# Placement of the second half's transpose and split items in the static plan of the pairwise-interaction kernel

A Trainium2 kernel in raw Bass, reviewed for correctness before it was run.

## The reference

~~~python
import numpy as np
import jax
import jax.numpy as jnp
def _softmax(x, axis=-1):
    return jax.nn.softmax(x, axis=axis)
def _gelu(x):
    return jax.nn.gelu(x, approximate=True)
def _silu(x):
    return jax.nn.silu(x)
def _sigmoid(x):
    return jax.nn.sigmoid(x)
def _layernorm(x, axis=-1, eps=1e-05):
    m = jnp.mean(x, axis=axis, keepdims=True)
    v = jnp.var(x, axis=axis, keepdims=True)
    return (x - m) / jnp.sqrt(v + eps)
def _scatter_add(tgt, idx, src, axis=0):
    return tgt.at[idx].add(src)
def _segment_sum(src, seg, n):
    return jax.ops.segment_sum(src, seg, n)
kernel_name = 'mk_dlrm_tower_d1_rec_r8_09a21f'
def setup_inputs(seed: int=0):
    np.random.seed(seed)
    _w = jnp.asarray
    def _rec_inputs():
        import jax
        import jax.numpy as jnp
        _tk = jax.random.key(seed)
        dense_ctx = jax.random.normal(jax.random.fold_in(_tk, 190), (1024, 16), jnp.float32)
        ids = jnp.stack([jax.random.randint(jax.random.fold_in(_tk, 200 + f), (1024,), 0, v, jnp.int32) for f, v in enumerate([1000, 1000, 12500, 1250, 125000, 125000, 1000, 1250, 125000, 1000, 12500, 12500, 1000, 1250, 1250, 1250, 12500, 12500, 1250, 1000, 1250, 12500, 12500, 1000, 1250, 1250, 12500, 1000, 1000, 1000, 1000, 1000])], axis=1)
        tbl_0 = 0.05 * jax.random.normal(jax.random.fold_in(_tk, 500 + 0), (1000, 64), jnp.float32)
        tbl_1 = 0.05 * jax.random.normal(jax.random.fold_in(_tk, 500 + 1), (1000, 64), jnp.float32)
        tbl_2 = 0.05 * jax.random.normal(jax.random.fold_in(_tk, 500 + 2), (12500, 64), jnp.float32)
        tbl_3 = 0.05 * jax.random.normal(jax.random.fold_in(_tk, 500 + 3), (1250, 64), jnp.float32)
        tbl_4 = 0.05 * jax.random.normal(jax.random.fold_in(_tk, 500 + 4), (125000, 64), jnp.float32)
        tbl_5 = 0.05 * jax.random.normal(jax.random.fold_in(_tk, 500 + 5), (125000, 64), jnp.float32)
        tbl_6 = 0.05 * jax.random.normal(jax.random.fold_in(_tk, 500 + 6), (1000, 64), jnp.float32)
        tbl_7 = 0.05 * jax.random.normal(jax.random.fold_in(_tk, 500 + 7), (1250, 64), jnp.float32)
        tbl_8 = 0.05 * jax.random.normal(jax.random.fold_in(_tk, 500 + 8), (125000, 64), jnp.float32)
        tbl_9 = 0.05 * jax.random.normal(jax.random.fold_in(_tk, 500 + 9), (1000, 64), jnp.float32)
        tbl_10 = 0.05 * jax.random.normal(jax.random.fold_in(_tk, 500 + 10), (12500, 64), jnp.float32)
        tbl_11 = 0.05 * jax.random.normal(jax.random.fold_in(_tk, 500 + 11), (12500, 64), jnp.float32)
        tbl_12 = 0.05 * jax.random.normal(jax.random.fold_in(_tk, 500 + 12), (1000, 64), jnp.float32)
        tbl_13 = 0.05 * jax.random.normal(jax.random.fold_in(_tk, 500 + 13), (1250, 64), jnp.float32)
        tbl_14 = 0.05 * jax.random.normal(jax.random.fold_in(_tk, 500 + 14), (1250, 64), jnp.float32)
        tbl_15 = 0.05 * jax.random.normal(jax.random.fold_in(_tk, 500 + 15), (1250, 64), jnp.float32)
        tbl_16 = 0.05 * jax.random.normal(jax.random.fold_in(_tk, 500 + 16), (12500, 64), jnp.float32)
        tbl_17 = 0.05 * jax.random.normal(jax.random.fold_in(_tk, 500 + 17), (12500, 64), jnp.float32)
        tbl_18 = 0.05 * jax.random.normal(jax.random.fold_in(_tk, 500 + 18), (1250, 64), jnp.float32)
        tbl_19 = 0.05 * jax.random.normal(jax.random.fold_in(_tk, 500 + 19), (1000, 64), jnp.float32)
        tbl_20 = 0.05 * jax.random.normal(jax.random.fold_in(_tk, 500 + 20), (1250, 64), jnp.float32)
        tbl_21 = 0.05 * jax.random.normal(jax.random.fold_in(_tk, 500 + 21), (12500, 64), jnp.float32)
        tbl_22 = 0.05 * jax.random.normal(jax.random.fold_in(_tk, 500 + 22), (12500, 64), jnp.float32)
        tbl_23 = 0.05 * jax.random.normal(jax.random.fold_in(_tk, 500 + 23), (1000, 64), jnp.float32)
        tbl_24 = 0.05 * jax.random.normal(jax.random.fold_in(_tk, 500 + 24), (1250, 64), jnp.float32)
        tbl_25 = 0.05 * jax.random.normal(jax.random.fold_in(_tk, 500 + 25), (1250, 64), jnp.float32)
        tbl_26 = 0.05 * jax.random.normal(jax.random.fold_in(_tk, 500 + 26), (12500, 64), jnp.float32)
        tbl_27 = 0.05 * jax.random.normal(jax.random.fold_in(_tk, 500 + 27), (1000, 64), jnp.float32)
        tbl_28 = 0.05 * jax.random.normal(jax.random.fold_in(_tk, 500 + 28), (1000, 64), jnp.float32)
        tbl_29 = 0.05 * jax.random.normal(jax.random.fold_in(_tk, 500 + 29), (1000, 64), jnp.float32)
        tbl_30 = 0.05 * jax.random.normal(jax.random.fold_in(_tk, 500 + 30), (1000, 64), jnp.float32)
        tbl_31 = 0.05 * jax.random.normal(jax.random.fold_in(_tk, 500 + 31), (1000, 64), jnp.float32)
        _rk = jax.random.fold_in(_tk, 7)
        W_top1 = 0.0441942 * jax.random.normal(jax.random.fold_in(_tk, 801), (512, 512), jnp.float32)
        W_top2 = 0.0441942 * jax.random.normal(jax.random.fold_in(_tk, 802), (512, 256), jnp.float32)
        W_top3 = 0.0625 * jax.random.normal(jax.random.fold_in(_tk, 803), (256, 1), jnp.float32)
        b_top1 = jnp.zeros((512,), jnp.float32)
        b_top2 = jnp.zeros((256,), jnp.float32)
        return (dense_ctx, ids, tbl_0, tbl_1, tbl_2, tbl_3, tbl_4, tbl_5, tbl_6, tbl_7, tbl_8, tbl_9, tbl_10, tbl_11, tbl_12, tbl_13, tbl_14, tbl_15, tbl_16, tbl_17, tbl_18, tbl_19, tbl_20, tbl_21, tbl_22, tbl_23, tbl_24, tbl_25, tbl_26, tbl_27, tbl_28, tbl_29, tbl_30, tbl_31, W_top1, b_top1, W_top2, b_top2, W_top3)
    dense_ctx, ids, tbl_0, tbl_1, tbl_2, tbl_3, tbl_4, tbl_5, tbl_6, tbl_7, tbl_8, tbl_9, tbl_10, tbl_11, tbl_12, tbl_13, tbl_14, tbl_15, tbl_16, tbl_17, tbl_18, tbl_19, tbl_20, tbl_21, tbl_22, tbl_23, tbl_24, tbl_25, tbl_26, tbl_27, tbl_28, tbl_29, tbl_30, tbl_31, W_top1, b_top1, W_top2, b_top2, W_top3 = _rec_inputs()
    def _L0_rec_setup():
        import jax, jax.numpy as jnp
        import numpy as np
        key = jax.random.key(seed)
        k1, k2 = jax.random.split(key)
        B, F, D = (512, 32, 64)
        P = F * (F - 1) // 2
        x = jax.random.normal(k1, (B, F, D), dtype=jnp.float32)
        W = jax.random.normal(k2, (P, D, D), dtype=jnp.float32) * (1.0 / np.sqrt(D))
        return {'x': x, 'W': W}
    _L0_rec_all = _L0_rec_setup()
    _L0_rec_in = {k: v for k, v in _L0_rec_all.items() if k in ('W',)}
    del _L0_rec_all
    return {'dense_ctx': dense_ctx, 'ids': ids, 'tbl_0': tbl_0, 'tbl_1': tbl_1, 'tbl_2': tbl_2, 'tbl_3': tbl_3, 'tbl_4': tbl_4, 'tbl_5': tbl_5, 'tbl_6': tbl_6, 'tbl_7': tbl_7, 'tbl_8': tbl_8, 'tbl_9': tbl_9, 'tbl_10': tbl_10, 'tbl_11': tbl_11, 'tbl_12': tbl_12, 'tbl_13': tbl_13, 'tbl_14': tbl_14, 'tbl_15': tbl_15, 'tbl_16': tbl_16, 'tbl_17': tbl_17, 'tbl_18': tbl_18, 'tbl_19': tbl_19, 'tbl_20': tbl_20, 'tbl_21': tbl_21, 'tbl_22': tbl_22, 'tbl_23': tbl_23, 'tbl_24': tbl_24, 'tbl_25': tbl_25, 'tbl_26': tbl_26, 'tbl_27': tbl_27, 'tbl_28': tbl_28, 'tbl_29': tbl_29, 'tbl_30': tbl_30, 'tbl_31': tbl_31, 'W_top1': W_top1, 'b_top1': b_top1, 'W_top2': W_top2, 'b_top2': b_top2, 'W_top3': W_top3, 'L0_rec_W': _L0_rec_in['W']}
def reference(dense_ctx, ids, tbl_0, tbl_1, tbl_2, tbl_3, tbl_4, tbl_5, tbl_6, tbl_7, tbl_8, tbl_9, tbl_10, tbl_11, tbl_12, tbl_13, tbl_14, tbl_15, tbl_16, tbl_17, tbl_18, tbl_19, tbl_20, tbl_21, tbl_22, tbl_23, tbl_24, tbl_25, tbl_26, tbl_27, tbl_28, tbl_29, tbl_30, tbl_31, W_top1, b_top1, W_top2, b_top2, W_top3, L0_rec_W):
    import jax
    import jax.numpy as jnp
    def _L0_rec_ref(x, W):
        import jax, jax.numpy as jnp
        import numpy as np
        F = x.shape[1]
        idx_i, idx_j = np.triu_indices(F, k=1)
        xi = x[:, idx_i, :]
        xj = x[:, idx_j, :]
        left = jnp.einsum('bpd,pde->bpe', xi, W)
        out = jnp.sum(left * xj, axis=-1)
        return out
    e = jnp.stack([tbl_0[ids[:, 0]], tbl_1[ids[:, 1]], tbl_2[ids[:, 2]], tbl_3[ids[:, 3]], tbl_4[ids[:, 4]], tbl_5[ids[:, 5]], tbl_6[ids[:, 6]], tbl_7[ids[:, 7]], tbl_8[ids[:, 8]], tbl_9[ids[:, 9]], tbl_10[ids[:, 10]], tbl_11[ids[:, 11]], tbl_12[ids[:, 12]], tbl_13[ids[:, 13]], tbl_14[ids[:, 14]], tbl_15[ids[:, 15]], tbl_16[ids[:, 16]], tbl_17[ids[:, 17]], tbl_18[ids[:, 18]], tbl_19[ids[:, 19]], tbl_20[ids[:, 20]], tbl_21[ids[:, 21]], tbl_22[ids[:, 22]], tbl_23[ids[:, 23]], tbl_24[ids[:, 24]], tbl_25[ids[:, 25]], tbl_26[ids[:, 26]], tbl_27[ids[:, 27]], tbl_28[ids[:, 28]], tbl_29[ids[:, 29]], tbl_30[ids[:, 30]], tbl_31[ids[:, 31]]], axis=1)
    z = _L0_rec_ref(e, L0_rec_W)
    z = z.reshape(z.shape[0], -1)
    h = jnp.concatenate([z, dense_ctx], axis=1)
    h = jnp.maximum(h @ W_top1 + b_top1, 0.0)
    h = jnp.maximum(h @ W_top2 + b_top2, 0.0)
    y = h @ W_top3
    return y
_drawn_inputs = setup_inputs
def setup_inputs(seed=0):
    import zlib
    import numpy as np
    out = dict(_drawn_inputs(seed))
    spreads = {'b_top1': (0.0, 0.1), 'b_top2': (0.0, 0.1)}
    factors = {}
    for name, (base, spread) in spreads.items():
        noise = np.random.default_rng([zlib.crc32(name.encode()), seed]).standard_normal(out[name].shape)
        drawn = base * np.exp(spread * noise) if base else spread * noise
        out[name] = jnp.asarray(drawn.astype(out[name].dtype))
    for name, factor in factors.items():
        out[name] = (out[name] * factor).astype(out[name].dtype)
    return out
~~~

## The kernel before

This version deadlocked:

~~~text
DeadlockException: Deadlock detected!
simulate(): machine quiescent with 37 timeline(s) still parked — deadlock:
  core 0 I-124: parked on SemWait { wait: SyncWait { sync_type: semaphore, id: 127, ant_name: Some("w_lo_by_pool"), wait_mode: sem_ge_imm, wait_value: Some(56), wait_reg: None }, receive_overhead_ns: 0 }
  core 0 I-1750: parked on SemWait { wait: SyncWait { sync_type: semaphore, id: 128, ant_name: Some("projected"), wait_mode: sem_ge_imm, wait_value: Some(120), wait_reg: None }, receive_overhead_ns: 11 }
  core 0 I-2748: parked on SemWait { wait: SyncWait { sync_type: semaphore, id: 118, ant_name: Some("transposed"), wait_mode: sem_ge_imm, wait_value: Some(20), wait_reg: None }, receive_overhead_ns: 4 }
  core 0 I-4235: parked on DeviceAcquire { device: Engine { engine: PE, component: WAIT_STAGE }, role: OTHER, parts: DeviceParts { mask: 65535, mode: 0 } }
  core 0 I-4235: parked on SemWait { wait: SyncWait { sync_type: semaphore, id: 123, ant_name: Some("x_hi_doubled"), wait_mode: sem_ge_imm, wait_value: Some(34), wait_reg: None }, receive_overhead_ns: 29 }
  core 0 I-4236: parked on DeviceAcquire { device: Engine { engine: PE, component: WAIT_STAGE }, role: OTHER, parts: DeviceParts { mask: 65535, mode: 0 } }
  core 0 I-4237: parked on DeviceAcquire { device: Engine { engine: PE, component: WAIT_STAGE }, role: OTHER, parts: DeviceParts { mask: 65535, mode: 0 } }
[cut]
~~~

~~~python
from contextlib import ExitStack
import numpy as np
import concourse.bass as bass
from concourse import mybir
ALU = mybir.AluOpType
ACT = mybir.ActivationFunctionType
F32 = mybir.dt.float32
F32R = mybir.dt.float32r
P = 128
B = 1024
F = 32
D = 64
FP = F // 2
HB = 512
HALVES = B // HB
BT = HB // P
NPAIR = F * (F - 1) // 2
NCTX = 16
STEPS = FP * HALVES
UNITS = 2 * NPAIR // 4 + FP // 2
CHUNK = 64
CHUNKS = UNITS // CHUNK
H1, H2 = 512, 256
RING = 3
REDUCE_LAG = 2
REDUCE_BATCH = 2
PRODS = REDUCE_LAG + REDUCE_BATCH
RAW = 2
WSLOTS = 4
GATHERS = 6
X_RING = 4
X_SLOTS = FP + 4
RESIDENT = 6
PIECE = 8
POOL_SPLITS = 8
def first_pair(i):
    return sum(F - 1 - a for a in range(i))
def step_of(g):
    return g // FP, FP - 1 - g % FP
def resident(g):
    return g % FP < RESIDENT
def fields_to_split(g):
    h, m = step_of(g)
    return [i for i in (2 * m + 1, 2 * m) if i < F - 1 and not (h and resident(g))]
def pieces_of_field(i):
    pairs = F - 1 - i
    return [(a, min(PIECE, pairs - a)) for a in range(0, pairs, PIECE)]
def groups_of_step(m):
    return [m] + list(range(FP - 1, m, -1))
def row_fields():
    rows = []
    for g in range(FP):
        m = step_of(g)[1]
        for k in groups_of_step(m):
            if k == m:
                rows.append((NPAIR + m, first_pair(2 * m)))
            else:
                for i in (2 * m, 2 * m + 1):
                    a = first_pair(i) + 2 * k - i - 1
                    rows.append((a, a + 1))
    return rows
def z_row(u):
    return 32 * (u % 4) + 2 * (u % CHUNK // 4)
def w1_rows():
    index = np.zeros((P, CHUNKS), np.int32)
    for u, (a, b) in enumerate(row_fields()):
        index[z_row(u), u // CHUNK] = a
        index[z_row(u) + 1, u // CHUNK] = b
    return index
def make_plan():
    groups, pieces, prepare = [], [], []
    units = 0
    for g in range(STEPS):
        for k in groups_of_step(step_of(g)[1]):
            groups.append((g, k, units))
            units += 1 if k == step_of(g)[1] else 2
        mine = []
        for i in fields_to_split(g):
            for a, n in pieces_of_field(i):
                mine.append(("split_w", len(pieces)))
                pieces.append((g, i, a, n))
        prepare.append((mine, [("transpose", g), ("split_x", (g, 0)), ("split_x", (g, 1))]))
    first = [next(G for G, x in enumerate(groups) if x[0] == g) for g in range(STEPS)] + [len(groups)]
    before = [[] for _ in groups]
    for g in range(STEPS):
        w, x = prepare[g]
        if g == 0:
            before[0] += w + x
            continue
        begin, end = first[g - 1], first[g]
        if g > FP // 2:
            end -= 2
        at = min(end, begin + 1) if g <= FP else max(first[g - X_RING + 1], end - 16)
        for n, piece in enumerate(w):
            spot = begin + n * (end - begin) // len(w)
            before[spot].append(piece)
        before[at] += x[:1]
        before[min(end, at + 3)] += x[1:2]
        before[min(end, at + 4)] += x[2:]
    plan, done, diagonal = [("context", h) for h in range(HALVES)], 0, -1
    def reduce_up_to(n):
        nonlocal done
        while done < n:
            plan.append(("reduce", done))
            done += 1
    for G, (g, k, u) in enumerate(groups):
        h, m = step_of(g)
        if k == m:
            reduce_up_to(diagonal + 1)
            diagonal = G
            if h and g % FP in (2, 3, 4):
                reduce_up_to(first[FP])
                plan.append((f"layer{g % FP - 1}", 0))
        plan += before[G]
        plan.append(("project", G))
        if G + 1 - done >= REDUCE_LAG + REDUCE_BATCH:
            reduce_up_to(done + REDUCE_BATCH)
    reduce_up_to(len(groups))
    plan += [(f"layer{n}", HALVES - 1) for n in (1, 2, 3)]
    return plan, groups, pieces
def dlrm_tower(nc, dense_ctx, ids, tables, W, W1, b1, W2, b2, W3, w1_index, out):
    plan, groups, pieces = make_plan()
    last_of_chunk = {}
    for G, (g, k, u) in enumerate(groups):
        n = 1 if k == step_of(g)[1] else 2
        for x in range(u, u + n):
            if x % CHUNK == CHUNK - 1:
                last_of_chunk[G] = x // CHUNK
    ctx = ExitStack()
    with ctx:
        def sb(name, shape, dt=F32):
            return ctx.enter_context(nc.sbuf_tensor(name, shape, dt))
        def sem(name):
            return ctx.enter_context(nc.semaphore(name))
        ids_sb = sb("ids_sb", [P, HALVES * BT, F], mybir.dt.int32)
        w1_index_sb = sb("w1_index_sb", [P, CHUNKS], mybir.dt.int32)
        context_rows = sb("context_rows", [P, HALVES * BT, NCTX])
        gathered = sb("gathered", [P, GATHERS, BT, 2, D])
        raw_w = sb("raw_w", [D, RAW, F - 1, D])
        w_split = sb("w_split", [P, WSLOTS, F, D], F32R)
        w_resident = sb("w_resident", [P, 2 * RESIDENT ** 2, D], F32R)
        x_hi = sb("x_hi", [P, X_RING, 2, HB], F32R)
        x_lo = sb("x_lo", [P, X_RING, 2, HB], F32R)
        X = sb("X", [P, X_SLOTS, HB])
        products = sb("products", [P, PRODS, 2, HB])
        diagonal = sb("diagonal", [P, HALVES, HB])
        ident = sb("ident", [P, P])
        ones_window = sb("ones_window", [P, 62])
        diag_window = sb("diag_window", [P, FP, 62])
        z = sb("z", [P, CHUNKS, HB])
        h1 = sb("h1", [P, H1 // P, HB])
        h2 = sb("h2", [P, H2 // P, HB])
        w1_sb = sb("w1_sb", [P, CHUNKS, H1])
        w2_sb = sb("w2_sb", [P, H1 // P, H2])
        w3_sb = sb("w3_sb", [P, H2 // P])
        b1_sb = sb("b1_sb", [P, H1 // P])
        b2_sb = sb("b2_sb", [P, H2 // P])
        y = h1[0:1, 0, :]
        left = ctx.enter_context(nc.psum_tensor("left", [P, RING, 2, HB], F32))
        xT = ctx.enter_context(nc.psum_tensor("xT", [P, HB], F32))
        z_sum = ctx.enter_context(nc.psum_tensor("z_sum", [P, HB], F32))
        ids_loaded = sem("ids_loaded")
        index_loaded = sem("index_loaded")
        context_loaded = sem("context_loaded")
        w1_loaded = sem("w1_loaded")
        mlp_loaded = sem("mlp_loaded")
        raw_loaded = [sem(f"raw_loaded{r}") for r in range(RAW)]
        rows_gathered = [sem(f"rows_gathered{r}") for r in range(GATHERS)]
        constants_zeroed = sem("constants_zeroed")
        ident_ready = sem("ident_ready")
        windows_ready = sem("windows_ready")
        diagonal_zeroed = sem("diagonal_zeroed")
        split_zeroed = sem("split_zeroed")
        transposed = sem("transposed")
        context_placed = sem("context_placed")
        x_hi_natural = sem("x_hi_natural")
        x_copied = sem("x_copied")
        x_lo_natural = sem("x_lo_natural")
        x_hi_doubled = sem("x_hi_doubled")
        x_lo_doubled = sem("x_lo_doubled")
        w_hi_ready = sem("w_hi_ready")
        w_lo_by_dve = sem("w_lo_by_dve")
        w_lo_by_pool = sem("w_lo_by_pool")
        projected = sem("projected")
        multiplied = sem("multiplied")
        reduced = sem("reduced")
        z_copied = sem("z_copied")
        layer_summed = sem("layer_summed")
        layer_copied = sem("layer_copied")
        y_stored = sem("y_stored")
        slot, freed, use, mlp_piece = {}, [], 0, 0
        for what, n in plan:
            if what == "project":
                slot[what, n] = use
                freed.append((multiplied, n + 1))
                use += 1
            elif what.startswith("layer"):
                for piece in range(2 if what == "layer1" else 1):
                    slot[what, n, piece] = use
                    mlp_piece += 1
                    freed.append((layer_copied, mlp_piece))
                    use += 1
        def claim(eng, n):
            if n >= RING:
                eng.wait_ge(*freed[n - RING])
            return n % RING
        def groups_through(g):
            return sum(1 for x in groups if x[0] <= g)
        diag_group = [next(G for G, x in enumerate(groups) if x[0] == g) for g in range(STEPS)]
        last_use = {}
        for G, (g, k, u) in enumerate(groups):
            last_use[step_of(g)[0], k] = G
        def units_through(G):
            g, k, u = groups[G]
            return u + (1 if k == step_of(g)[1] else 2)
        DVE_PIECES = sum(1 for x in pieces if x[0] < POOL_SPLITS)
        loads = [(g, i) for g in range(STEPS) for i in fields_to_split(g)]
        last_piece = {x[:2]: n for n, x in enumerate(pieces)}
        def weights(g, i, part, cell, n):
            s = g % FP
            if resident(g):
                at = 2 * (s * s + (s + 1) * (i % 2)) + cell
                return w_resident[part, at:at + n, :]
            return w_split[part, i % WSLOTS, cell:cell + n, :]
        def wait_w_lo(eng, n):
            if n >= DVE_PIECES:
                eng.wait_ge(w_lo_by_pool, n - DVE_PIECES + 1)
            else:
                eng.wait_ge(w_lo_by_dve, n + 1)
        def x_slot(h, k):
            return (FP * h + FP - 1 - k) % X_SLOTS
        block = ctx.enter_context(nc.Block())
        def split_w_lo(eng, n, made):
            g, i, a, pairs = pieces[n]
            load = loads.index((g, i))
            eng.wait_ge(w_hi_ready, n + 1)
            cell = a + 1 - i % 2
            eng.tensor_tensor(weights(g, i, slice(D, P), cell, pairs), raw_w[:, load % RAW, a:a + pairs, :],
                              weights(g, i, slice(0, D), cell, pairs).bitcast(F32), ALU.subtract).then_inc(made, 1)
        @block.sync
        def _(sp):
            sp.dma_start(ids_sb[:, :, :], ids.rearrange("(t p) f -> p t f", p=P)).then_inc(ids_loaded, 16)
            sp.dma_start(context_rows[:, :, :], dense_ctx.rearrange("(t p) f -> p t f", p=P)).then_inc(context_loaded, 16)
            sp.dma_start(w1_index_sb[:, :], w1_index).then_inc(index_loaded, 16)
            for n, (g, i) in enumerate(loads):
                if n >= RAW:
                    wait_w_lo(sp, last_piece[loads[n - RAW]])
                a, pairs = first_pair(i), F - 1 - i
                sp.dma_start(raw_w[:, n % RAW, 0:pairs, :],
                             W[a:a + pairs].rearrange("p d e -> d p e")).then_inc(raw_loaded[n % RAW], 16)
                if n == 6:
                    sp.dma_start(w2_sb[:, :, :], W2.rearrange("(c p) n -> p c n", p=P)).then_inc(mlp_loaded, 16)
                    with nc.allow_non_contiguous_dma(reason="a few hundred words"):
                        sp.dma_start(w3_sb[:, :], W3.rearrange("(c p) n -> p (c n)", p=P)).then_inc(mlp_loaded, 16)
                        sp.dma_start(b1_sb[:, :], b1.rearrange("(c p) -> p c", p=P)).then_inc(mlp_loaded, 16)
                        sp.dma_start(b2_sb[:, :], b2.rearrange("(c p) -> p c", p=P)).then_inc(mlp_loaded, 16)
            for h in range(HALVES):
                sp.wait_ge(layer_copied, 4 * (h + 1))
                sp.dma_start(out[h * HB:(h + 1) * HB, :].rearrange("b o -> o b"), y).then_inc(y_stored, 16)
            sp.wait_ge(y_stored, 16 * HALVES)
        @block.gpsimd
        def _(pool):
            nc.gpsimd.memset(ident[:, :], 0.0).then_inc(constants_zeroed, 1)
            nc.gpsimd.memset(ones_window[:, :], 0.0).then_inc(constants_zeroed, 1)
            nc.gpsimd.memset(diag_window[:, :, :], 0.0).then_inc(constants_zeroed, 1)
            pool.wait_ge(constants_zeroed, 3)
            nc.gpsimd.affine_select(out=ident[:, :], in_=ident[:, :], compare_op=ALU.not_equal, fill=1.0, base=0,
                                    pattern=[[-1, P]], channel_multiplier=1).then_inc(ident_ready, 1)
            pool.wait_ge(ids_loaded, 16)
            def gather(g):
                h, m = step_of(g)
                if g >= GATHERS:
                    pool.wait_ge(transposed, HALVES + g - GATHERS + 1)
                for odd in (0, 1):
                    for t in range(BT):
                        f = 2 * m + odd
                        pool.indirect_dma_start(
                            out=gathered[:, g % GATHERS, t, odd, :], out_offset=None, in_=tables[f],
                            in_offset=bass.IndirectOffsetOnAxis(ap=ids_sb[:, h * BT + t, f:f + 1], axis=0),
                        ).then_inc(rows_gathered[g % GATHERS], 16)
            def gather_w1():
                pool.wait_ge(index_loaded, 16)
                for c in range(CHUNKS):
                    pool.indirect_dma_start(
                        out=w1_sb[:, c, :], out_offset=None, in_=W1,
                        in_offset=bass.IndirectOffsetOnAxis(ap=w1_index_sb[:, c:c + 1], axis=0),
                    ).then_inc(w1_loaded, 16)
            for g in range(GATHERS):
                gather(g)
            for what, n in plan:
                if what == "transpose" and n + GATHERS < STEPS:
                    if n + GATHERS == FP:
                        gather_w1()
                    gather(n + GATHERS)
                elif what == "split_w" and n >= DVE_PIECES:
                    split_w_lo(pool, n, w_lo_by_pool)
        @block.vector
        def _(dve):
            nc.vector.memset(diagonal[:, :, :], 0.0).then_inc(diagonal_zeroed, 1)
            nc.vector.memset(w_split[:, 0:WSLOTS:2, 0, :].bitcast(F32), 0.0).then_inc(split_zeroed, 1)
            for g in range(RESIDENT):
                nc.vector.memset(weights(g, 2 * step_of(g)[1], slice(0, P), 0, 1).bitcast(F32), 0.0).then_inc(split_zeroed, 1)
            dve.wait_ge(constants_zeroed, 3)
            nc.vector.memset(ones_window[0:D, 30:31], 1.0).then_inc(windows_ready, 1)
            nc.vector.memset(ones_window[D:P, 31:32], 1.0).then_inc(windows_ready, 1)
            nc.vector.memset(diag_window[D:P, :, 31:32], 1.0).then_inc(windows_ready, 1)
            dve.wait_ge(ident_ready, 1)
            nc.vector.tensor_copy(diag_window[0:NCTX, :, 30], ident[0:NCTX, 0:FP]).then_inc(windows_ready, 1)
            def split_x(g, odd):
                dve.wait_ge(x_hi_natural, 2 * (g + 1))
                dve.wait_ge(x_copied, g + 1)
                h, m = step_of(g)
                if g >= X_RING:
                    dve.wait_ge(projected, groups_through(g - X_RING))
                at = slice(D * odd, D * odd + D)
                nc.vector.tensor_tensor(x_lo[at, g % X_RING, odd, :], X[at, x_slot(h, m), :],
                                        x_hi[at, g % X_RING, odd, :].bitcast(F32), ALU.subtract).then_inc(x_lo_natural, 1)
            def multiply(G):
                g, k, u = groups[G]
                h, m = step_of(g)
                s = slot["project", G] % RING
                dve.wait_ge(projected, G + 1)
                if k == m:
                    if g % FP == 0:
                        dve.wait_ge(context_placed, h + 1)
                    else:
                        dve.wait_ge(reduced, units_through(diag_group[g - 1]))
                    nc.vector.tensor_tensor(diagonal[D:P, h, :], left[D:P, s, 0, :], X[D:P, x_slot(h, k), :],
                                            ALU.mult).then_inc(multiplied, 1)
                    return
                if G >= PRODS:
                    dve.wait_ge(reduced, units_through(G - PRODS))
                nc.vector.tensor_tensor(products[:, G % PRODS, :, :], left[:, s, :, :],
                                        X[:, x_slot(h, k):x_slot(h, k) + 1, :].to_broadcast([P, 2, HB]), ALU.mult).then_inc(multiplied, 1)
            for what, n in plan:
                if what == "split_x":
                    split_x(*n)
                elif what == "split_w" and n < DVE_PIECES:
                    split_w_lo(dve, n, w_lo_by_dve)
                elif what == "project":
                    multiply(n)
        @block.scalar
        def _(act):
            def place_context(h):
                act.wait_ge(transposed, h + 1)
                act.wait_ge(diagonal_zeroed, 1)
                nc.scalar.activation(diagonal[0:NCTX, h, :], xT[0:NCTX, :], ACT.Copy).then_inc(context_placed, 1)
            def read_transposed(g):
                h, m = step_of(g)
                act.wait_ge(transposed, HALVES + g + 1)
                if g >= X_RING:
                    act.wait_ge(projected, groups_through(g - X_RING))
                for odd in (0, 1):
                    at = slice(D * odd, D * odd + D)
                    nc.scalar.activation(x_hi[at, g % X_RING, odd, :], xT[at, :], ACT.Copy).then_inc(x_hi_natural, 1)
                if g >= X_SLOTS:
                    act.wait_ge(multiplied, last_use[step_of(g - X_SLOTS)] + 1)
                nc.scalar.activation(X[:, x_slot(h, m), :], xT[:, :], ACT.Copy).then_inc(x_copied, 1)
                for odd in (0, 1):
                    at, other = slice(D * odd, D * odd + D), slice(D - D * odd, P - D * odd)
                    nc.scalar.activation(x_hi[other, g % X_RING, odd, :], xT[at, :], ACT.Copy).then_inc(x_hi_doubled, 1)
            def double_lo(g, odd):
                act.wait_ge(x_lo_natural, 2 * g + odd + 1)
                at, other = slice(D * odd, D * odd + D), slice(D - D * odd, P - D * odd)
                nc.scalar.activation(x_lo[other, g % X_RING, odd, :], x_lo[at, g % X_RING, odd, :].bitcast(F32),
                                     ACT.Copy).then_inc(x_lo_doubled, 1)
            def round_w(n):
                g, i, a, pairs = pieces[n]
                load = loads.index((g, i))
                act.wait_ge(raw_loaded[load % RAW], 16 * (load // RAW + 1))
                if g >= 2:
                    act.wait_ge(projected, groups_through(g - 2))
                nc.scalar.activation(weights(g, i, slice(0, D), a + 1 - i % 2, pairs),
                                     raw_w[:, load % RAW, a:a + pairs, :], ACT.Copy).then_inc(w_hi_ready, 1)
            def copy_z(G):
                c = last_of_chunk[G]
                act.wait_ge(reduced, CHUNK * (c + 1))
                if c >= CHUNKS:
                    act.wait_ge(layer_summed, 4 * (c // CHUNKS - 1) + 2)
                nc.scalar.activation(z[:, c % CHUNKS, :], z_sum[:, :], ACT.Copy).then_inc(z_copied, 1)
            def relu(what, h, piece):
                s = slot[what, h, piece] % RING
                n = 4 * h + {"layer1": 0, "layer2": 2}[what] + piece
                act.wait_ge(layer_summed, n + 1)
                act.wait_ge(mlp_loaded, 64)
                if what == "layer1" and h:
                    act.wait_ge(y_stored, 16 * h)
                for j in (0, 1):
                    c = 2 * piece + j
                    to, bias = (h1, b1_sb) if what == "layer1" else (h2, b2_sb)
                    ins = nc.scalar.activation(to[:, c, :], left[:, s, j, :], ACT.Relu, bias=bias[:, c:c + 1])
                ins.then_inc(layer_copied, 1)
            for what, n in plan:
                if what == "context":
                    place_context(n)
                elif what == "transpose":
                    read_transposed(n)
                elif what == "split_x":
                    double_lo(*n)
                elif what == "split_w":
                    round_w(n)
                elif what == "reduce" and n in last_of_chunk:
                    copy_z(n)
                elif what in ("layer1", "layer2"):
                    for piece in range(2 if what == "layer1" else 1):
                        relu(what, n, piece)
                elif what == "layer3":
                    act.wait_ge(layer_summed, 4 * n + 4)
                    nc.scalar.activation(y, left[0:1, slot[what, n, 0] % RING, 0, :],
                                         ACT.Copy).then_inc(layer_copied, 1)
        @block.tensor
        def _(pe):
            def transpose_context(h):
                if h == 0:
                    pe.wait_ge(ident_ready, 1)
                    pe.wait_ge(context_loaded, 16)
                else:
                    pe.wait_ge(context_placed, h)
                for t in range(BT):
                    ins = nc.tensor.transpose(xT[0:NCTX, t * P:(t + 1) * P], context_rows[:, h * BT + t, :], ident[:, :])
                ins.then_inc(transposed, 1)
            def transpose_x(g):
                pe.wait_ge(rows_gathered[g % GATHERS], 16 * 2 * BT * (g // GATHERS + 1))
                if g == 0:
                    pe.wait_ge(context_placed, HALVES)
                else:
                    pe.wait_ge(x_hi_doubled, 2 * g)
                for t in range(BT):
                    ins = nc.tensor.transpose(xT[:, t * P:(t + 1) * P],
                                              gathered[:, g % GATHERS, t, :, :].rearrange("p a d -> p (a d)"), ident[:, :])
                ins.then_inc(transposed, 1)
            def project(G):
                g, k, u = groups[G]
                m = step_of(g)[1]
                if k == m:
                    pe.wait_ge(x_hi_doubled, 2 * (g + 1))
                    pe.wait_ge(x_lo_doubled, 2 * (g + 1))
                    if fields_to_split(g):
                        wait_w_lo(pe, last_piece[g, 2 * m])
                    pe.wait_ge(split_zeroed, 1 + RESIDENT)
                s = claim(pe, slot["project", G])
                for odd in ([0] if k == m else [0, 1]):
                    w = weights(g, 2 * m + odd, slice(0, P), 2 * (k - m - odd), 2).rearrange("p a e -> p (a e)")
                    nc.tensor.matmul(left[:, s, odd, :], w, x_hi[:, g % X_RING, odd, :], start=True, stop=False)
                    ins = nc.tensor.matmul(left[:, s, odd, :], w, x_lo[:, g % X_RING, odd, :], start=False, stop=True)
                ins.then_inc(projected, 1)
            def reduce(G):
                g, k, u = groups[G]
                h, m = step_of(g)
                if G == 0:
                    pe.wait_ge(windows_ready, 4)
                pe.wait_ge(multiplied, G + 1)
                told = 0
                for j in range(1 if k == m else 2):
                    v = u + j
                    q, t = v % 4, v % CHUNK // 4
                    if v % CHUNK == 0 and v:
                        pe.wait_ge(z_copied, v // CHUNK)
                    window = diag_window[:, m, :] if k == m else ones_window[:, :]
                    ins = nc.tensor.matmul(z_sum[32 * q:32 * q + 32, :], window[:, 30 - 2 * t:62 - 2 * t],
                                           diagonal[:, h, :] if k == m else products[:, G % PRODS, j, :],
                                           start=(t == 0), stop=(t == CHUNK // 4 - 1))
                    if v % CHUNK == CHUNK - 1 and v + 1 < units_through(G):
                        ins.then_inc(reduced, 1)
                        told += 1
                ins.then_inc(reduced, j + 1 - told)
            def layer(what, h):
                stationary, moving, chunks = {
                    "layer1": (w1_sb, z, CHUNKS), "layer2": (w2_sb, h1, H1 // P), "layer3": (w3_sb, h2, H2 // P)}[what]
                if what == "layer1":
                    pe.wait_ge(w1_loaded, 16 * CHUNKS)
                    pe.wait_ge(z_copied, CHUNKS * (h + 1))
                elif what == "layer2":
                    pe.wait_ge(mlp_loaded, 64)
                    pe.wait_ge(layer_copied, 4 * h + 2)
                else:
                    pe.wait_ge(layer_copied, 4 * h + 3)
                for piece in range(2 if what == "layer1" else 1):
                    s = claim(pe, slot[what, h, piece])
                    for j in range(1 if what == "layer3" else 2):
                        n = 2 * piece + j
                        for c in range(chunks):
                            if what == "layer3":
                                to, w = left[0:1, s, 0, :], w3_sb[:, c:c + 1]
                            else:
                                to, w = left[:, s, j, :], stationary[:, c, n * P:(n + 1) * P]
                            ins = nc.tensor.matmul(to, w, moving[:, c, :], start=(c == 0), stop=(c == chunks - 1))
                    ins.then_inc(layer_summed, 1)
            for what, n in plan:
                if what == "context":
                    transpose_context(n)
                elif what == "transpose":
                    transpose_x(n)
                elif what == "project":
                    project(n)
                elif what == "reduce":
                    reduce(n)
                elif what.startswith("layer"):
                    layer(what, n)
def kernel(**inputs):
    import concourse.bacc as _bacc
    from concourse.bass_utils import run_bass_kernel_spmd as _run
    nc = _bacc.Bacc("TRN2", target_bir_lowering=False, num_devices=1)
    arrays = {}
    def given(name, a):
        a = np.ascontiguousarray(a)
        arrays[f"in_{name}_dram"] = a
        return nc.dram_tensor(f"in_{name}_dram", a.shape, mybir.dt.from_np(a.dtype), kind="ExternalInput").ap()
    tables = [given(f"tbl_{f}", inputs[f"tbl_{f}"]) for f in range(F)]
    args = [given(n, inputs[n]) for n in ("L0_rec_W", "W_top1", "b_top1", "W_top2", "b_top2", "W_top3")]
    ctx_and_ids = [given(n, inputs[n]) for n in ("dense_ctx", "ids")]
    index = given("w1_rows", w1_rows())
    out = nc.dram_tensor("out_0_dram", (B, 1), F32, kind="ExternalOutput").ap()
    dlrm_tower(nc, *ctx_and_ids, tables, *args, index, out)
    r = _run(nc, [arrays], core_ids=[0])
    return r.results[0]["out_0_dram"]
~~~

## The change

The kernel runs a fixed plan that Pool, DVE, ACT and the PE walk in order, and `make_plan` decides before which projection each transpose, x split and weight split is placed. For steps after 16, the change places a step's transpose no earlier than four groups after the previous step's. It still respects the x ring (`first[g - X_RING + 1]`) and the end of the preceding step. The aim is to prepare the short steps at the start of the second batch half well ahead, with transposes and splits in step order, since `transposed` and `x_hi_doubled` count steps in that order.

~~~diff
--- before.py
+++ after.py
@@ -89,9 +89,12 @@
             continue
         begin, end = first[g - 1], first[g]
         if g > FP // 2:
             end -= 2
-        at = min(end, begin + 1) if g <= FP else max(first[g - X_RING + 1], end - 16)
+        if g <= FP:
+            at = min(end, begin + 1)
+        else:
+            at = min(end, max(first[g - X_RING + 1], end - 16, at + 4))
         for n, piece in enumerate(w):
             spot = begin + n * (end - begin) // len(w)
             before[spot].append(piece)
         before[at] += x[:1]
~~~

## The check

The check is the build for the chip, then a run in the instruction-level simulator with its race detector on. The run must end, and the outputs must be finite and agree with the reference within bounds. The ways it can end:

A. it passes
B. a data race: two accesses to the same memory (SBUF, PSUM or DRAM) that nothing orders, a PSUM bank conflict among them
C. a semaphore race: a wait that different increments can meet, or an increment or clear that is not ordered with a wait and can change what the wait sees
D. deadlock or hang: instructions wait on each other for ever, whether the build finds the cycle, the simulator stops, or the run times out
E. NaN or inf turns up in an output or on the way
F. wrong values: finite, but they differ from the reference by more than the check allows
G. a read of memory that was never written or still holds another tile's data, or an access out of bounds
H. the build refuses the kernel: no space, an operand or instruction that the hardware rules do not allow, or a check of the builder such as low-precision accumulation
I. the chip stops the program with an error

## The review, before the run

**Old failure.** `first[g]` is g(g+1)/2 up to 136 at g=16, then 136+s(s+1)/2 with s=g-16. Step 16 had at=121. Step 17 had max(105, 135-16)=119, so its transpose came before step 16's. The PE then sat at `pe.wait_ge(x_hi_doubled, 2 * g)` with value 34, which needs step 16. That matches the parked instruction.

**New positions.** From g=16 on, `at` is 121, 125, 129, 136, 140, 144, 148, 152, 156, 163, 173, 184, 196, 209, 223, 238. This rises strictly.
- The splits sit at at+3 and at+4. Step 17 has 128/129, step 18 has 132/133, step 19 has 139/140 and step 20 has 143/144. They are in step order too.
- Where step g's second split and step g+1's transpose share a spot, step g was appended first.
- `end` for step 17 is 135, below its begin of 136, but steps 16 to 21 have no weight pieces. No index leaves `before`.

**Deadlock, the place of least trust.** Every wait must point to an earlier plan item, or forward within its own item.
- `read_transposed` waits for `groups_through(g - X_RING)`, which is `first[g-3]`. Step 17 needs 105 at 125, step 18 needs 120 at 129, step 19 needs 136 at 136 and step 20 needs 137 at 140. In each case those projections are already issued by the PE.
- The diagonal projection needs both splits. The last split sits at 125, 129, 133, 140, 144 and 148 for steps 16 to 21, before first = 136, 137, 139, 142, 146 and 151.
- The X slot wait for step 20 is `multiplied` >= 122 at 140. Step 31 needs 133 at 238. Both are met.
- Pool's `gather(n + GATHERS)` waits only for the transpose of its own item.
- `round_w` for step 22 needs projected 151, and its first spot is 151. Later steps follow the same rule.
- SP's load n waits for load n-2's low pieces, which are earlier in the plan.
- Before project G at most three groups are unreduced, so the wait on `units_through(G - PRODS)` is covered.
- A unit pair across a chunk border is released by the `told` increment.
- Layers 1 to 3 of half 0 come at groups 139, 142 and 146. Chunk 4's `copy_z` comes later and finds `layer_summed` >= 2.

**Races.**
- x_hi and x_lo slots: rewritten after `projected` for step g-4, whose projections waited on `x_lo_doubled`.
- xT: the PE waits for the last ACT copy, and ACT waits on `transposed`.
- z_sum: `reduced` and `z_copied` order the PE and ACT.
- left: `claim` waits for the reader three uses back. Its six banks are separate from xT and z_sum. The Trainium skill's PSUM page requires ordering engines by bank and quadrant, and this does so.
- w_split: fields mod 4 repeat every two steps, and `groups_through(g - 2)` guards the reuse.
- raw_w, gathered, h1/y and h2: each reuse is ordered by w_lo, `transposed`, `y_stored` or `layer_summed`.

**Semaphores.** Each compute semaphore has one incrementing engine. Each `rows_gathered` slot counts 128 per use and cannot be reissued before its transpose. `raw_loaded` has one DMA outstanding per semaphore. `mlp_loaded` is awaited only at 64, its full total.

**Indices and reads.** There are 256 units per half and 512 W1 rows, each placed once. Cell 0 of even fields is zeroed. Resident cells total 72. All 128 z_sum rows are started at t=0, one quadrant at a time, so the zero regions do not collide.

**Numerics.** Hi/lo products cover all four terms. The reduction and MLP run in fp32.

**Build.** The same instruction forms already reached simulation. Only their order changes.

A 0.86, B 0.03, C 0.02, D 0.04, E 0.005, F 0.03, G 0.01, H 0.003, I 0.002.

Forecast: A.

## The result

The version passed the check.

## Why

**What the earlier run decides.** The version before stopped in a deadlock, and one parked line reads `x_hi_doubled` with `wait_value: Some(34)`. `transpose_x(g)` waits for `2 * g`, so 34 is the wait of step 17's transpose. Step 16's diagonal projection, group 136, also waits for 34 through `2 * (g + 1)`, but the parked wait for `projected` >= 120 shows that the PE had not yet projected group 119.

In the old plan step 17's transpose stood before group 119, from max(105, 135 - 16). Step 16's stood before group 121. So on the PE the waiter, transpose 17, came first, and the holder, transpose 16, came later in the same stream.

By then `x_hi_doubled` could reach only 32, from steps 0 to 15. The next two counts needed ACT's `read_transposed(17)`, which also came first in ACT's stream and waits for `transposed` >= 20, so it needed the parked transpose and the one behind it. DVE's `projected` >= 120 fits this, since `multiply(119)` waits for a projection that the PE never reached.

**Why the new order holds.** The line `at = min(end, max(first[g - X_RING + 1], end - 16, at + 4))` carries the previous step's `at` forward. The positions for steps 16 to 31 are 121, 125, 129, 136, 140, 144, 148, 152, 156, 163, 173, 184, 196, 209, 223 and 238. Every `x_hi_doubled` wait now points to an earlier item. The old list of transposes had a single inversion, step 17 before 16. Steps 16, 19 and 25 to 31 keep their old places.

**Splits.** From step 16 on, the second split sits at most four groups after its transpose, and the next transpose is at least four after. At a shared spot, such as 125, the earlier step was appended first. So `x_lo_natural` and `x_lo_doubled`, which also count steps in order, still mean what their waits assume.

**Ring of x.** `read_transposed` waits for `groups_through(g - X_RING)`, which equals `first[g - 3]`. Step 19 is exact: it needs 136 and stands before group 136. The others need no more than their own position, so the projections they wait for precede them in the PE's stream.

**Arrival before use.** The last splits of steps 16 to 21 are at 125, 129, 133, 140, 144 and 148. Their diagonal projections are 136, 137, 139, 142, 146 and 151. A transpose placed after its own diagonal projection would park the PE in `pe.wait_ge(x_hi_doubled, 2 * (g + 1))` (by reading, not run).

**X slots.** Step 20 reuses step 0's slot and waits for `multiplied` >= 122 at position 140. Group 121 is the last reader of that slot.

**xT and the gathers.** The PE overwrites `xT` only after both doubled copies of the previous step, which are ACT's last reads of it. Pool's next gather into a slot waits for the `transposed` count of the same plan item.

**Small slips.** Leaving out `at + 4` gives the earlier version, which deadlocked. The new outer `min(end, ...)` never binds: every `at` above is already below its `end`, so dropping it would change nothing (by count, not run).

**What is not settled.** The pass does not show that four is the smallest usable distance. By reading, any positive distance keeps the transposes in order (not run). The log is cut after seven of 37 parked timelines, so the other waits in that stall were not seen. The accuracy margin is not shown either.

## On a chip

The order rests on semaphore waits in the code and not on simulated timing, but the pass does not measure how the chip rounds or multiplies the `float32r` halves, and nothing shown settles that. The Trainium skill's PSUM page says that two engines on one bank and quadrant at the same time raise an error on the chip. By the code `left`, `xT` and `z_sum` are each guarded against this, but no chip run is shown.

## The review in hindsight

The forecast was right. The deciding step was to compute `at` for all sixteen later steps, find that "This rises strictly", and then compare each wait value with that position, such as "step 19 needs 136 at 136". It first explained the old stall by matching the value 34 to step 17, which showed what the change had to restore.

It also checked the places that an ordering fix could have disturbed: shared spots, the split order, the X slots, the layers of the first half and the gathers. No real flaw stands out. It could have added that the outer `min` never binds, that only one pair of transposes had been out of order, and that step 16's diagonal projection waits for 34 too, so that the value alone does not name the parked item.

## What to carry to other kernels

When several engines walk one static plan and semaphores count steps, tabulate the position of each counted item and check that it rises in the order in which the counter counts. Look first where the placement formula changes, as at `g <= FP` here, because the two branches can cross. Then compare each wait value with what stands earlier in the holder's own stream, taking exact equalities such as 136 at 136 with most care.
